# A change to a kernel

A Trainium2 kernel in raw Bass. Each change is traced through the code before it is run; then its result is given, and at the end why.

## The inputs

From the reference program:

~~~python
kernel_name = 'mk_adj_resnorm_d2_adj_r2_bc81e4'
_drawn_inputs = setup_inputs
def setup_inputs(seed: int=0):
    np.random.seed(seed)
    _w = jnp.asarray
    def _rec_inputs():
        import jax
        import jax.numpy as jnp
        _gk = jax.random.key(seed)
        x = -0.0005207 + 1.001 * jax.random.normal(jax.random.fold_in(_gk, 1), (8192, 128), jnp.float32)
        _a = jax.random.bernoulli(jax.random.fold_in(_gk, 2), 0.00195312, (8192, 8192))
        _a = jnp.logical_or(_a, jnp.swapaxes(_a, -1, -2))
        _a = jnp.logical_or(_a, jnp.eye(8192, dtype=bool))
        adj = _a.astype(jnp.int32)
        return (x, adj)
    x, adj = _rec_inputs()
    def _L0_gnn_setup():
        import jax, jax.numpy as jnp
        import numpy as np
        N = 4096
        D_IN = 128
        D_OUT = 128
        NEG_INF = -9000000000000000.0
        key = jax.random.key(seed)
        k1, k2, k3, k4 = jax.random.split(key, 4)
        node_features = jax.random.normal(k1, (N, D_IN), dtype=jnp.float32)
        adjacency_matrix = jax.random.randint(k2, (N, N), 0, 2, dtype=jnp.int32)
        W = jax.random.normal(k3, (D_OUT, D_IN), dtype=jnp.float32) / np.sqrt(D_IN)
        b_W = jnp.zeros((D_OUT,), dtype=jnp.float32)
        a_vec = jax.random.normal(k4, (2 * D_OUT,), dtype=jnp.float32) / np.sqrt(2 * D_OUT)
        b_a = jnp.zeros((1,), dtype=jnp.float32)
        return {'node_features': node_features, 'adjacency_matrix': adjacency_matrix, 'W': W, 'b_W': b_W, 'a_vec': a_vec, 'b_a': b_a}
    _L0_gnn_all = _L0_gnn_setup()
    _L0_gnn_in = {k: v for k, v in _L0_gnn_all.items() if k in ('W', 'b_W', 'a_vec', 'b_a')}
    del _L0_gnn_all
    def _L1_gnn_setup():
        import jax, jax.numpy as jnp
        import numpy as np
        N, IN_DIM, OUT_DIM = (4096, 128, 128)
        NEG_INF = -1000000000.0
        key = jax.random.key(seed)
        k1, k2, k3, k4 = jax.random.split(key, 4)
        X = jax.random.normal(k1, (N, IN_DIM), dtype=jnp.float32)
        A = jax.random.randint(k2, (N, N), 0, 2).astype(jnp.int32)
        W_fc = jax.random.normal(k3, (IN_DIM, OUT_DIM), dtype=jnp.float32) * (1.0 / np.sqrt(IN_DIM))
        b_fc = jnp.zeros((OUT_DIM,), dtype=jnp.float32)
        w_att = jax.random.normal(k4, (2 * OUT_DIM,), dtype=jnp.float32) * (1.0 / np.sqrt(2 * OUT_DIM))
        b_att = jnp.zeros((), dtype=jnp.float32)
        return {'X': X, 'A': A, 'W_fc': W_fc, 'b_fc': b_fc, 'w_att': w_att, 'b_att': b_att}
    _L1_gnn_all = _L1_gnn_setup()
    _L1_gnn_in = {k: v for k, v in _L1_gnn_all.items() if k in ('W_fc', 'b_fc', 'w_att', 'b_att')}
    del _L1_gnn_all
    return {'x': x, 'adj': adj, 'L0_gnn_W': _L0_gnn_in['W'], 'L0_gnn_b_W': _L0_gnn_in['b_W'], 'L0_gnn_a_vec': _L0_gnn_in['a_vec'], 'L0_gnn_b_a': _L0_gnn_in['b_a'], 'L1_gnn_W_fc': _L1_gnn_in['W_fc'], 'L1_gnn_b_fc': _L1_gnn_in['b_fc'], 'L1_gnn_w_att': _L1_gnn_in['w_att'], 'L1_gnn_b_att': _L1_gnn_in['b_att']}
def setup_inputs(seed=0):
    import zlib
    import numpy as np
    out = dict(_drawn_inputs(seed))
    spreads = {'L0_gnn_b_W': (0.0, 0.1), 'L1_gnn_b_fc': (0.0, 0.1)}
    factors = {}
    for name, (base, spread) in spreads.items():
        noise = np.random.default_rng([zlib.crc32(name.encode()), seed]).standard_normal(out[name].shape)
        drawn = base * np.exp(spread * noise) if base else spread * noise
        out[name] = jnp.asarray(drawn.astype(out[name].dtype))
    for name, factor in factors.items():
        out[name] = (out[name] * factor).astype(out[name].dtype)
    return out
~~~

## The kernel

This version passes the check below. Parts that the changes do not touch are left out, as marked.

~~~python
def build_two_layer_gat(nc, x, adj, w0, w0t, b0_col, b0, a12, ba, w1, b1, watt, packer, eye, out):
    import concourse.bass as bass
    from concourse import mybir
    from contextlib import ExitStack
    dt = mybir.dt
    F32, F16, F8 = dt.float32, dt.float16, dt.float8e4
    FLAG = dt.float8e3
    U8, U16, U32, I8, I32 = dt.uint8, dt.uint16, dt.uint32, dt.int8, dt.int32
    ALU, ACT, AX = mybir.AluOpType, mybir.ActivationFunctionType, mybir.AxisListType
    MAX = bass.bass_isa.ReduceOp.max
    ds = bass.ds
    P = 128
    N, D = x.shape
    TILES = N // P
    QUARTERS = 4
    CH = N // QUARTERS
    JQ = CH // P
    JH = TILES // 2
    QK = CH // (2 * P)
    WCOLS = CH // 2
    HALF = D + 1
    COLS = 2 * HALF
# ... lines 23 to 25 left out
    GJ = 8
    NG = TILES // GJ
    SLOPE = 0.2
    EPS = 1e-5
    LO = 2.0 ** 11
    TOP = 2.0 ** 25
    MASK = 0x4040
# ... lines 33 to 39 stand in the diff
    x_tiles = x.rearrange("(k p e) d -> e k p d", p=P, e=2)
    out_tiles = out.rearrange("(k p e) d -> e k p d", p=P, e=2)
    words_dram = nc.dram_tensor("words_dram", (TILES, P, WCOLS), U16, kind="Internal").ap()
    xh_dram = nc.dram_tensor("xh_dram", (TILES, P, 2 * D), F32, kind="Internal").ap()
    def row(dram, t):
        return dram[ds(t, 1)].rearrange("o p d -> p (o d)")
# ... lines 46 to 48 left out
    with ctx:
        def sb(name, shape, dtype):
            return ctx.enter_context(nc.sbuf_tensor(name, shape, dtype))
        def pb(name, shape, dtype):
            return ctx.enter_context(nc.psum_tensor(name, shape, dtype))
        def sem(name):
            return ctx.enter_context(nc.semaphore(name))
        s2_row = sb("s2_row", [P, N], F32)
        wts_pos = sb("wts_pos", [P, TILES, COLS], F16)
        wts_neg = sb("wts_neg", [P, TILES, COLS], F16)
        adj_in = sb("adj_in", [P, QUARTERS, CH], I32)
        h1_all = adj_in[:, :, :].rearrange("p q c -> p (q c)").bitcast(F32).rearrange("p (t d) -> p t d", d=D)
        present = sb("present", [P, QUARTERS, CH], U8)
        words_in = present[:, :, :].rearrange("p q c -> p (q c)").bitcast(U16).rearrange(
            "p (s w) -> p s w", w=WCOLS)
        edges = sb("edges", [P, QUARTERS, CH], U8)
        codes = sb("codes", [P, 2, CH], U8)
        words = sb("words", [P, 2, QK, P], U16)
# ... lines 67 to 73 left out
        XBUFS = 4
        acc = sb("acc", [P, 2, 2 * COLS], F32)
        early = NG // 2
        under_masks = masks[:, 1].rearrange("p a k i -> p (a k i)").bitcast(F32)
        slots_pos = [scratch[:, n % 2, :] for n in range(NG)]
        low_wts = wts_pos[:, :, :].rearrange("p t c -> p (t c)").bitcast(F32)
        slots_neg = [under_masks[:, n * GJ * D:(n + 1) * GJ * D] for n in range(early)] + [
# ... lines 81 to 88 stand in the diff
        num = scratch[:, 0, 6 * D:6 * D + HALF]
        guarded = sb("guarded", [P, HALF], F32)
        pre = scratch[:, 0, 4 * D:6 * D].rearrange("p (b d) -> p b d", b=2)
        w0_sb = sb("w0_sb", [P, D], F32)
        h_rhs = sb("h_rhs", [P, D + 2], F32)
        b0_row = sb("b0_row", [P, D], F32)
        w1_sb = sb("w1_sb", [P, D], F32)
        eye_sb = sb("eye_sb", [P, P], F32)
        rep = sb("rep", [P, P], F32)
        x1T_sb = rep
        ones = w0_sb
        b1_row = sb("b1_row", [P, D], F32)
        wdst_row = sb("wdst_row", [P, D], F32)
        mean_row = sb("mean_row", [P, HALF], F32)
        hsum = h_rhs[:, 0:D]
        a12_sb = sb("a12_sb", [P, 2], F32)
        b0_sb = sb("b0_sb", [P, 1], F32)
        dn = sb("dn", [P, 2, TILES, 2], F16)
        ba_sb = sb("ba_sb", [P, 1], F32)
        s12 = sb("s12", [P, TILES, 2], F32)
        s_dst = sb("s_dst", [P, TILES], F32)
# ... lines 110 to 113 left out
        alpha = sb("alpha", [P, TILES], F32)
        beta = sb("beta", [P, TILES], F32)
        v = sb("v", [P, 2, TILES], F32)
# ... lines 117 to 123 stand in the diff
        minus_half = sb("minus_half", [P, 1], F32)
        iszero = sb("iszero", [P, 1], F32)
        rden = sb("rden", [P, 2], F32)
# ... lines 127 to 129 left out
        rstd = sb("rstd", [P, 2], F32)
        psum = pb("psum", [P, 8, 512], F32)
# ... lines 132 to 137 stand in the diff
        const_in, eye_in, later_in = sem("const_in"), sem("eye_in"), sem("later_in")
        w0t_in, bias_in, dve_const, branch_half = sem("w0t_in"), sem("bias_in"), sem("dve_const"), sem("branch_half")
        x_in_landed = [sem(f"x_in_landed{k}") for k in range(XSLOTS)]
        small_done, h_rhs_ready = sem("small_done"), sem("h_rhs_ready")
        xT_done, xT_copied = sem("xT_done"), sem("xT_copied")
        h_done, h_added, h_out = sem("h_done"), sem("h_added"), sem("h_out")
        s2_done, s2_copied = sem("s2_done"), sem("s2_copied")
        setup = sem("setup")
        hmax_in, hmax_out = sem("hmax_in"), sem("hmax_out")
        hsum_done, h_summed = sem("hsum_done"), sem("h_summed")
        bias_ready, rows_in, rows_out, exp_out = sem("bias_ready"), sem("rows_in"), sem("rows_out"), sem("exp_out")
        scaled, s12_made = sem("scaled"), sem("s12_made")
# ... lines 150 to 152 left out
        den_step = sem("den_step")
        adj_landed = [sem(f"adj_landed{q}") for q in range(QUARTERS)]
        present_made, signs_made, branch_made = sem("present_made"), sem("signs_made"), sem("branch_made")
        edges_low, edges_high = sem("edges_low"), sem("edges_high")
        pairs_made, codes_made = sem("pairs_made"), sem("codes_made")
        words_turned = [sem("words_turned0"), sem("words_turned1")]
        words_stored = [sem("words_stored0"), sem("words_stored1")]
        shares_done = sem("shares_done")
        masks_made, acc_done, acc_copied = sem("masks_made"), sem("acc_done"), sem("acc_copied")
        x_res_landed = [sem("x_res_landed0"), sem("x_res_landed1")]
        fold, stats_made, veps_made, rstd_made = sem("fold"), sem("stats_made"), sem("veps_made"), sem("rstd_made")
        x1_made, x1T_done, x1T_copied, h1_done = sem("x1_made"), sem("x1T_done"), sem("x1T_copied"), sem("h1_done")
        h1_biased, h1_made, hsum_added = sem("h1_biased"), sem("h1_made"), sem("hsum_added")
# ... lines 166 to 173 stand in the diff
        fold1, stats1, veps1, rstd1, out_made = sem("fold1"), sem("stats1"), sem("veps1"), sem("rstd1"), sem("out_made")
        out_stored = [sem("out_stored0"), sem("out_stored1")]
        act_passed, dve_passed, pe_passed, sp_passed = sem("act_passed"), sem("dve_passed"), sem("pe_passed"), sem("sp_passed")
        block = ctx.enter_context(nc.Block())
        CONSTS = 3
        LATER = 3
        def product(engine, slot, vkind, g, src):
            return engine.tensor_tensor(
                slot.rearrange("p (j d) -> p j d", d=D), src[:, GJ * g:GJ * (g + 1), :],
                vK[:, vkind, GJ * g:GJ * (g + 1)].unsqueeze(2).to_broadcast([P, GJ, D]), ALU.mult)
        def denominator_columns(engine, wts, vkind, g):
            return engine.tensor_copy(wts[:, GJ * g:GJ * (g + 1), :].rearrange("p j (s c) -> p j s c", s=2)[:, :, :, D],
                                      dn[:, vkind, GJ * g:GJ * (g + 1), :])
        def high_half(wts, slot, g, scale):
            return nc.scalar.mul(wts[:, GJ * g:GJ * (g + 1), 0:D], slot.rearrange("p (j d) -> p j d", d=D), scale)
        def low_half(wts, vkind, slot, g):
            denominator_columns(nc.vector, wts, vkind, g)
# ... lines 191 to 203 stand in the diff
            return masks[:, 1 if isinstance(t, int) and t in (2, 3) else 0, b]
        @block.sync
        def _(sp):
            def load_x(c):
                if c >= XSLOTS:
                    sp.wait_ge(xT_done, c - XSLOTS + 1)
# ... lines 210 to 278 left out
            for t in range(1, 5):
                iteration(t)
            with sp.Fori(0, (TILES - 10) // 2) as u:
# ... lines 282 to 289 stand in the diff
                             xh_dram[GJ * g:GJ * (g + 1), :, D:2 * D].rearrange("t p d -> p t d")).then_inc(
                    h1_in[g], 16)
            def load_words(t, b, first=False):
                if not first:
                    sp.wait_ge(any_made, t - 1)
                sp.dma_start(words_in[:, b, :], row(words_dram, t)).then_inc(words_landed[b], 16)
            def load_x1(t, b, first=False):
                if first:
                    sp.wait_ge(fold, STEPS0 * (TILES - 1 + b))
                else:
                    sp.wait_ge(fold1, STEPS1 * (t - 1))
                sp.dma_start(x_res[:, b, :], xh_dram[ds(t, 1), :, 0:D].rearrange(
                    "o p d -> p (o d)")).then_inc(x1_landed[b], 16)
# ... lines 303 to 326 stand in the diff
                    load_words(t + 2, b)
                    load_x1(t, b)
                    store_out(b, u)
            for b in range(2):
                load_x1(TILES - 2 + b, b)
                store_out(b, JH - 2)
# ... lines 333 to 337 left out
        def _(act):
# ... lines 339 to 434 left out
            def iteration(n, u=0, last=False):
                copy_acc(n - 1, u)
                if n == 3:
                    copy_x1T(0)
                if n >= 4:
                    copy_x1T(n - 2, u)
                if not last:
                    make_present(0, n + 3, u)
                    if n == 3:
                        copy_x1T(1)
                    make_present(1, n + 3, u)
                    make_signs(2, n + 3, u)
                    make_present(2, n + 3, u)
                    make_signs(3, n + 3, u)
                    make_present(3, n + 3, u)
            for t in range(1, 5):
                iteration(t)
# ... lines 452 to 487 stand in the diff
            nc.vector.memset(minus_half[:, :], -0.5)
            nc.vector.memset(eps[:, :], EPS)
# ... lines 490 to 492 left out
            nc.vector.tensor_tensor(cst[:, 8:9], small_ps[:, 2:3], ba_sb[:, 0:1], ALU.add).then_inc(h_rhs_ready, 1)
# ... lines 494 to 560 left out
            def step(ins):
                steps[0] += 1
                ins.then_inc(setup, 1)
                dve.wait_ge(setup, steps[0])
# ... lines 565 to 578 left out
            def scales(layer_done):
                step(nc.vector.tensor_scalar(cst[:, 5:6], cst[:, 1:2], 1e-30, None, ALU.max))
                step(nc.vector.tensor_scalar(cst[:, 5:6].bitcast(I32), cst[:, 5:6].bitcast(I32), 0x7F800000,
                                             None, ALU.bitwise_and))
                step(nc.vector.reciprocal(cst[:, 6:7], cst[:, 5:6]))
                nc.vector.tensor_scalar(cst[:, 8:9], cst[:, 6:7], 1.0 / N, None, ALU.mult)
                step(nc.vector.tensor_scalar(cst[:, 7:8], cst[:, 6:7], TOP, None, ALU.mult))
            def scaled_v(kinds):
                if 1 in kinds:
                    nc.vector.tensor_scalar(vK[:, 1, :], v[:, 1, :], cst[:, 7:8], None, ALU.mult)
                else:
                    nc.vector.tensor_scalar(vK[:, 1, :], v[:, 0, :], cst[:, 7:8], 1.0 / LO, ALU.mult, ALU.mult)
                nc.vector.tensor_scalar(vK[:, 0, :], v[:, 0, :], cst[:, 7:8], None, ALU.mult).then_inc(scaled, 1)
            def scaled_denominators(kinds):
                for kind in kinds:
                    nc.vector.tensor_scalar(vD[:, kind, :], v[:, kind, :], TOP, None, ALU.mult).then_inc(den_step, 1)
                den_steps[0] += len(kinds)
                dve.wait_ge(den_step, den_steps[0])
            def denominators(kinds):
                for kind in kinds:
                    nc.vector.tensor_scalar(dn[:, kind, :, 0], vD[:, kind, :], 1.0 / LO, None, ALU.mult).then_inc(den_step, 1)
                dve.wait_ge(den_step, den_steps[0] + len(kinds))
                for kind in kinds:
                    nc.vector.scalar_tensor_tensor(dn[:, kind, :, 1], dn[:, kind, :, 0], -LO, vD[:, kind, :],
                                                   ALU.mult, ALU.add).then_inc(den_step, 1)
                den_steps[0] += 2 * len(kinds)
                dve.wait_ge(den_step, den_steps[0])
# ... lines 606 to 611 left out
            def unpack(src, dst, odd):
                for q in range(QUARTERS):
                    last = unpack_quarter(src, dst, odd, q)
                return last
            def make_masks(n, u=0):
                t, b = 2 * u + n, n % 2
                dve.wait_ge(words_turned[b], 16 * (u + n // 2 + 1))
                if n == 2:
                    for q in range(QUARTERS - 1, -1, -1):
                        dve.wait_ge(shares_done, 2 * (QUARTERS - q))
                        for kind in range(2):
                            last = unpack_quarter(words[:, b], masks[:, b, kind], 1 - kind, q)
                    last.then_inc(masks_made, 1)
                    return
                if n > 2:
                    dve.wait_ge(acc_done, t - 1)
                unpack(words[:, b], masks[:, b, 1], 0)
                unpack(words[:, b], masks[:, b, 0], 1).then_inc(masks_made, 1)
            den_steps = [0]
# ... lines 631 to 655 stand in the diff
                chained(nc.vector.bn_stats(bn[:, :], pre[:, b, :]))
                dve.sem_inc(dve_passed, 1)
                nc.vector.bn_aggr(mv[:, b, :], bn[:, :]).then_inc(stats, 1)
            def normalise(t, b, ready, made, stored, nth):
# ... lines 660 to 662 left out
                nc.vector.tensor_scalar(xh[:, b, 0:D], pre[:, b, :], mv[:, b, 0:1], rstd[:, b:b + 1],
                                        ALU.subtract, ALU.mult).then_inc(made, 1)
            def finish_h1(n, u=0):
                t, b = 2 * u + n, n % 2
                dve.wait_ge(h1_done, t + 1)
                if n:
# ... lines 669 to 678 stand in the diff
                    dve.wait_ge(lo_pos, n - 1)
                product(nc.vector, slots_pos[n], 0, g, h_all).then_inc(y_pos, 1)
                if n in neg_on_dve:
                    if n >= early + 2:
                        dve.wait_ge(lo_neg, n - 1)
                    product(nc.vector, slots_neg[n], 1, g, h_all).then_inc(y_neg_dve, 1)
# ... lines 685 to 690 left out
            for n in range(NG):
# ... lines 692 to 704 left out
                if n in (2, 4, 7):
                    make_edges_low((2, 4, 7).index(n) + 1)
                if n == 5:
                    dve.wait_ge(lo_neg, early)
                    make_masks(1)
                dve.wait_ge(hi_pos, n + 1)
# ... lines 711 to 736 stand in the diff
                iteration(t)
# ... lines 738 to 791 stand in the diff
                for k in range(2):
                    iteration1(2 * u + k + 3, 1 - k, u + 2, 16 * u + 48)
            iteration1(TILES - 1, 1, JH, None, last=True)
            iteration1(TILES, 0, JH, None, last=True)
        @block.gpsimd
        def _(pool):
            pool.wait_ge(hmax_in, CHUNKS + 1)
            nc.gpsimd.partition_all_reduce(cst[:, 0:2], cst[:, 0:2], P, MAX).then_inc(hmax_out, 1)
            def inverse_std(t, b, made, veps_s, done):
                pool.wait_ge(made, t + 1)
                nc.gpsimd.tensor_tensor(veps[:, :], mv[:, b, 1:2], eps[:, :], ALU.add).then_inc(veps_s, 1)
                pool.wait_ge(veps_s, t + 1)
                nc.gpsimd.tensor_tensor(rstd[:, b:b + 1], veps[:, :], minus_half[:, :], ALU.pow).then_inc(done, 1)
            def add_h(t, b):
                pool.wait_ge(h1_made, t + 1)
                nc.gpsimd.tensor_tensor(hsum[:, :], hsum[:, :], xh[:, b, D:2 * D], ALU.add).then_inc(hsum_added, 1)
# ... lines 808 to 813 stand in the diff
                    inverse_std(t, 1 - k, stats_made, veps_made, rstd_made)
                    add_h(t - 1, k)
# ... lines 816 to 837 stand in the diff
        @block.tensor
        def _(pe):
# ... lines 840 to 883 left out
            def multiply(t, b, jobs=()):
# ... lines 885 to 887 left out
                for j in range(TILES):
                    n, j = j, TILES - 1 - j
                    for kind, wts in ((1, wts_neg), (0, wts_pos)):
                        last = nc.tensor.matmul(acc_ps[b][kind][:, 0:COLS], stationary(masks[:, b, kind], j),
# ... lines 892 to 895 left out
                last.then_inc(acc_done, 1)
            def transpose_x1(t, b):
                pe.wait_ge(x1_made, t + 1)
                nc.tensor.transpose(x1T_ps[:, 0:P], xh[:, b, 0:D], eye_sb[:, :]).then_inc(x1T_done, 1)
            def make_h1(t, older=True):
                pe.wait_ge(x1T_copied, t + 1)
# ... lines 902 to 907 stand in the diff
                if n == 3:
                    jobs += [(2, lambda: transpose_x1(0, 0)), (8, lambda: make_h1(0, older=False)),
# ... lines 910 to 917 stand in the diff
            pe.wait_ge(h_rhs_ready, 4)
            for j in range(TILES - 1, -1, -1):
                last = nc.tensor.matmul(mean_ps[:, 0:D], ones[:, :], h_all[:, j, :], start=(j == TILES - 1),
                                        stop=(j == 0))
                if j % GJ == 0:
# ... lines 923 to 931 left out
            beside = {5: (0, 1, 2), 6: (3, 4, 5), 7: (6, 7)}
            pe.wait_ge(masks_made, 1)
            for n in range(NG):
# ... lines 935 to 937 left out
                if n == NG - 1:
                    pe.wait_ge(shares_done, NG)
                    pe.sem_inc(acc_done, 1)
                for m in beside.get(n, ()):
                    if m == 0:
# ... lines 943 to 980 stand in the diff
                    multiply1(2 * u + b, b)
def kernel(x, adj, L0_gnn_W, L0_gnn_b_W, L0_gnn_a_vec, L0_gnn_b_a, L1_gnn_W_fc, L1_gnn_b_fc, L1_gnn_w_att,
# ... lines 983 to 1000 left out
    ins = [nc.dram_tensor(name, a.shape, mybir.dt.from_np(a.dtype), kind="ExternalInput").ap()
# ... lines 1002 to 1005 left out
~~~

## The check

Each version is built for the chip and then run in the instruction-level simulator with its race detector on. The run must end, and the outputs must be finite and agree with the reference within bounds. A version can fail by a data race, a semaphore race, a deadlock, NaN or inf, wrong values, a read of memory that it has not written, or a refusal by the build. The simulator fills memory that was never written with NaN and refuses most reads of bytes that still belong to an earlier tile.

## Change 1, to the kernel above

~~~diff
--- before.py
+++ after.py
@@ -33,7 +33,7 @@
     NEG_BYTE = 31
     POS_BITS = 0x20202020
     STEPS0 = 8
-    STEPS1 = 7
+    STEPS1 = 8
     adj_v = adj.rearrange("(k p e) (q c) -> e k p q c", p=P, e=2, q=QUARTERS)
     x_chunks = x.rearrange("(c k p e) d -> c p k (e d)", k=XT // 2, p=P, e=2)
     XSLOTS = 4
@@ -81,8 +81,14 @@
             (low_wts[:, 0:GJ * D], acc[:, :, :].rearrange("p b c -> p (b c)")[:, 0:GJ * D])[n % 2]
             for n in range(early, NG)]
         neg_on_dve = (0, 3, 6)
-        slots1 = [wts_neg[:, :, :].rearrange("p t c -> p (t c)").bitcast(F32)[:, g * GJ * D:(g + 1) * GJ * D]
-                  for g in range(NG)]
+        FIRST = NG - 1
+        TA = GJ * FIRST
+        wts_first = s2_row[:, :].bitcast(F16)[:, 0:TA * COLS].rearrange("p (t c) -> p t c", c=COLS)
+        flat_edges = edges[:, :, :].rearrange("p q c -> p (q c)").bitcast(F32)
+        flat_present = present[:, :, :].rearrange("p q c -> p (q c)").bitcast(F32)
+        slots1 = (flat_edges[:, 0:GJ * D], flat_edges[:, GJ * D:2 * GJ * D], flat_present[:, GJ * D:2 * GJ * D],
+                  codes[:, :, :].rearrange("p b c -> p (b c)").bitcast(F32))
+        y1_on_dve = (0, 1)
         x_res = sb("x_res", [P, 2, D], F32)
         xh = scratch[:, 0, 0:4 * D].rearrange("p (b d) -> p b d", b=2)
         total = scratch[:, 1, 0:COLS]
@@ -117,7 +123,9 @@
         vK = sb("vK", [P, 2, TILES], F32)
         vD = guarded[:, 0:2 * TILES].rearrange("p (k t) -> p k t", k=2)
         chunk_max = sb("chunk_max", [P, CHUNKS], F32)
-        hmax_t = sb("hmax_t", [P, TILES], F32)
+        top = sb("top", [P, 4], F32)
+        k1 = sb("k1", [P, 8], F32)
+        scale_first = sb("scale_first", [P, 1], F32)
         cst = sb("cst", [P, 10], F32)
         sig_bias = sb("sig_bias", [P, 1], F32)
         eps = sb("eps", [P, 1], F32)
@@ -132,6 +140,8 @@
         bank = [psum[:, i, :] for i in range(8)]
         acc_ps = [(bank[0], bank[1]), (bank[2], bank[3])]
         x1T_ps, h1_ps = bank[6], bank[7]
+        top_ps, square_ps = bank[5][:, 0:P], bank[4]
+        acc1_ps = [(bank[0], bank[1]), (bank[2], bank[3]), (bank[4], bank[5])]
         xT_ps, s2_ps, small_ps, mean_ps = bank[0:2], bank[6:8], bank[7], bank[5]
         def h_ps(b):
             return psum[:, 2 + 2 * b:4 + 2 * b, 0:2 * (D + 2)].rearrange("p n (k c) -> p n k c", c=D + 2)
@@ -166,8 +176,9 @@
         xh_stored = [sem("xh_stored0"), sem("xh_stored1")]
         h1_in = [sem(f"h1_in{g}") for g in range(NG)]
         max1_in, max1_out = sem("max1_in"), sem("max1_out")
-        y1, hi1, lo1 = sem("y1"), sem("hi1"), sem("lo1")
-        y1_pool, left1, lo1_pool = sem("y1_pool"), sem("left1"), sem("lo1_pool")
+        y1_dve, y1_act, hi1, lo1 = sem("y1_dve"), sem("y1_act"), sem("hi1"), sem("lo1")
+        shifted, scale_made = sem("shifted"), sem("scale_made")
+        squared, squares_summed, k1_in, k1_out = sem("squared"), sem("squares_summed"), sem("k1_in"), sem("k1_out")
         words_landed = [sem("words_landed0"), sem("words_landed1")]
         any_made, masks1_made, acc1_done, acc1_copied = sem("any_made"), sem("masks1_made"), sem("acc1_done"), sem("acc1_copied")
         x1_landed = [sem("x1_landed0"), sem("x1_landed1")]
@@ -191,13 +202,6 @@
             return nc.vector.scalar_tensor_tensor(
                 wts[:, GJ * g:GJ * (g + 1), HALF:HALF + D], wts[:, GJ * g:GJ * (g + 1), 0:D], -LO,
                 slot.rearrange("p (j d) -> p j d", d=D), ALU.mult, ALU.add)
-        def left_over(wts, slot, g):
-            blocks = slot.rearrange("p (j d) -> p j d", d=D)
-            return nc.gpsimd.tensor_tensor(blocks, blocks, wts[:, GJ * g:GJ * (g + 1), 0:D], ALU.subtract)
-        def low_from_left_over(wts, slot, g):
-            return nc.scalar.mul(wts[:, GJ * g:GJ * (g + 1), HALF:HALF + D], slot.rearrange("p (j d) -> p j d", d=D), LO)
-        pool_groups = [g for g in range(NG) if g % 3 == 2 or g == NG - 1]
-        dve_groups = [g for g in range(NG) if g not in pool_groups]
         def stationary(mask, j):
             return mask[:, j // 2, :].rearrange("p (i e) -> p i e", e=2)[:, :, j % 2].bitcast(F8)
         def mask1(t, b):
@@ -282,8 +286,8 @@
                 for k in range(2):
                     iteration(k + 5, u)
             iteration(TILES - 5)
-            for t in range(TILES - 4, TILES):
-                iteration(t, fed=False, turned=t + 2 < TILES, stored=t + 1 < TILES)
+            for t in range(TILES - 4, TILES - 2):
+                iteration(t, fed=False)
             sp.wait_ge(present_made, 4 * TILES)
             def load_h1(g):
                 sp.dma_start(h1_all[:, GJ * g:GJ * (g + 1), :],
@@ -303,24 +307,26 @@
             def store_out(b, u):
                 sp.wait_ge(out_made, 2 * u + b + 1)
                 sp.dma_start(node_rows(out_tiles, b, u), xh[:, b, 0:D]).then_inc(out_stored[b], 16)
-            for b in range(2):
-                sp.wait_ge(words_stored[b], 16 * JH)
+            for g in range(FIRST):
+                load_h1(g)
+            iteration(TILES - 2, fed=False, turned=False)
             sp.wait_ge(edges_high, TILES)
             for t in range(2):
+                sp.wait_ge(words_stored[t], 16 * JH)
                 load_words(t, t, first=True)
-            sp.wait_ge(xh_stored[0], 16 * (JH - 1))
-            sp.wait_ge(xh_stored[1], 16 * (JH - 1))
-            for g in range(NG - 1):
-                load_h1(g)
+            iteration(TILES - 1, fed=False, turned=False, stored=False)
+            for b in range(2):
+                sp.wait_ge(xh_stored[b], 16 * (JH - 1))
+            sp.dma_start(h1_all[:, TA:TILES - 2, :],
+                         xh_dram[TA:TILES - 2, :, D:2 * D].rearrange("t p d -> p t d")).then_inc(h1_in[FIRST], 16)
+            load_x1(0, 0, first=True)
+            load_words(2, 0)
+            load_words(3, 1)
             for t in range(TILES - 2, TILES):
                 store_xh(t)
             for b in range(2):
                 sp.wait_ge(xh_stored[b], 16 * JH)
-            load_h1(NG - 1)
-            for t in range(2):
-                load_x1(t, t, first=True)
-            for t in (0, 1):
-                load_words(t + 2, t)
+            load_x1(1, 1, first=True)
             with sp.Fori(0, (TILES - 4) // 2) as u:
                 for b in range(2):
                     t = 2 * u + b + 2
@@ -452,36 +458,59 @@
             with act.Fori(0, (TILES - 8) // 2) as u:
                 for k in range(2):
                     iteration(k + 5, u)
-            for t in range(TILES - 3, TILES):
-                iteration(t, last=True)
+            def high_first(g):
+                if g == 0:
+                    act.wait_ge(branch_made, TILES)
+                if g in y1_on_dve:
+                    act.wait_ge(y1_dve, g + 1)
+                else:
+                    act.wait_ge(h1_in[g], 16)
+                    if g >= len(slots1):
+                        act.wait_ge(lo1, g - len(slots1) + 1)
+                    slot = slots1[g % len(slots1)].rearrange("p (j d) -> p j d", d=D)
+                    for j in range(GJ):
+                        last = nc.scalar.mul(slot[:, j, :], h1_all[:, GJ * g + j, :],
+                                             vK[:, 0, GJ * g + j:GJ * g + j + 1])
+                    last.then_inc(y1_act, 1)
+                    act.wait_ge(y1_act, g - len(y1_on_dve) + 1)
+                high_half(wts_first, slots1[g % len(slots1)], g, 1.0 / LO).then_inc(hi1, 1)
+            iteration(TILES - 3, last=True)
+            act.wait_ge(shifted, 1)
+            nc.scalar.activation(v[:, 0, 0:TA], s_dst[:, 0:TA], ACT.Exp, bias=top[:, 1:2]).then_inc(exp_out, 1)
+            for g in y1_on_dve:
+                high_first(g)
+            act.wait_ge(scaled, 2)
+            act.wait_ge(words_turned[1], 16 * JH)
+            high_first(2)
+            iteration(TILES - 2, last=True)
+            high_first(3)
+            high_first(4)
+            iteration(TILES - 1, last=True)
+            high_first(5)
             copy_x1T(TILES - 2)
+            high_first(6)
             copy_acc(TILES - 1)
             copy_x1T(TILES - 1)
-            act.wait_ge(max1_out, 3)
-            nc.scalar.activation(v[:, 0, :], s_dst[:, :], ACT.Exp, bias=cst[:, 3:4]).then_inc(exp_out, 1)
-            def lo_half1(g):
-                act.wait_ge(left1, pool_groups.index(g) + 1)
-                low_from_left_over(wts_pos, slots1[g], g).then_inc(lo1_pool, 1)
-            for g in range(NG):
-                if g in pool_groups:
-                    act.wait_ge(y1_pool, pool_groups.index(g) + 1)
-                    high_half(wts_pos, slots1[g], g, 1.0).then_inc(hi1, 1)
-                else:
-                    act.wait_ge(y1, dve_groups.index(g) + 1)
-                    high_half(wts_pos, slots1[g], g, 1.0 / LO).then_inc(hi1, 1)
-                if g - 1 in pool_groups:
-                    lo_half1(g - 1)
-            lo_half1(NG - 1)
-            def copy_acc1(t, b, older=True):
+            act.wait_ge(shifted, 2)
+            nc.scalar.activation(v[:, 0, TA:TILES], s_dst[:, TA:TILES], ACT.Exp, bias=top[:, 3:4]).then_inc(exp_out, 1)
+            nc.scalar.activation(scale_first[:, :], top[:, 0:1], ACT.Exp, bias=top[:, 3:4]).then_inc(scale_made, 1)
+            act.wait_ge(y1_dve, len(y1_on_dve) + 1)
+            high_half(wts_neg, slots1[0], FIRST, 1.0 / LO).then_inc(hi1, 1)
+            def copy_acc1(n, u=0):
+                t, b = 2 * u + n, n % 2
                 act.wait_ge(acc1_done, t + 1)
-                if older:
+                if n == 0:
+                    act.wait_ge(scale_made, 1)
+                if n >= 2:
                     act.wait_ge(fold1, STEPS1 * (t - 2) + 1)
-                nc.scalar.copy(acc[:, b, 0:COLS], acc_ps[b][0][:, 0:COLS]).then_inc(acc1_copied, 1)
-            copy_acc1(0, 0, older=False)
-            copy_acc1(1, 1, older=False)
-            with act.Fori(1, JH) as u:
-                for b in range(2):
-                    copy_acc1(2 * u + b, b)
+                first, rest = acc1_ps[2 if n == 2 else b]
+                nc.scalar.mul(acc[:, b, 0:COLS], first[:, 0:COLS], scale_first[:, 0:1])
+                nc.scalar.copy(acc[:, b, COLS:2 * COLS], rest[:, 0:COLS]).then_inc(acc1_copied, 1)
+            for t in range(4):
+                copy_acc1(t)
+            with act.Fori(0, (TILES - 4) // 2) as u:
+                for k in range(2):
+                    copy_acc1(k + 4, u)
         @block.vector
         def _(dve):
             nc.vector.memset(sig_bias[:, :], -32.0).then_inc(dve_const, 1)
@@ -631,25 +660,23 @@
             scales(0)
             dve.wait_ge(exp_out, 1)
             scaled_v((0, 1))
-            def fold_tile(done, t, b, two_branches, copied, landed, nth, stats):
+            def fold_tile(done, t, b, descale, copied, landed, nth, stats):
                 n = [0]
-                count = STEPS0 if two_branches else STEPS1
+                count = STEPS0
                 def chained(ins):
                     n[0] += 1
                     ins.then_inc(done, 1)
                     dve.wait_ge(done, count * t + n[0])
                 dve.wait_ge(copied, t + 1)
-                src = acc[:, b, 0:COLS]
-                if two_branches:
-                    chained(nc.vector.tensor_tensor(total[:, :], acc[:, b, 0:COLS], acc[:, b, COLS:2 * COLS], ALU.add))
-                    src = total[:, :]
+                chained(nc.vector.tensor_tensor(total[:, :], acc[:, b, 0:COLS], acc[:, b, COLS:2 * COLS], ALU.add))
+                src = total[:, :]
                 chained(nc.vector.scalar_tensor_tensor(num[:, :], src[:, HALF:COLS], 1.0 / LO, src[:, 0:HALF],
                                                        ALU.mult, ALU.add))
                 chained(nc.vector.tensor_scalar(iszero[:, :], num[:, D:HALF], 0.0, None, ALU.is_equal))
                 chained(nc.vector.scalar_tensor_tensor(guarded[:, :], mean_row[:, :], iszero[:, 0:1], num[:, :],
                                                        ALU.mult, ALU.add))
                 chained(nc.vector.reciprocal(rden[:, 0:1], guarded[:, D:HALF]))
-                chained(nc.vector.tensor_scalar(rden[:, 1:2], rden[:, 0:1], cst[:, 5:6], None, ALU.mult))
+                chained(nc.vector.tensor_scalar(rden[:, 1:2], rden[:, 0:1], descale, None, ALU.mult))
                 dve.wait_ge(landed, nth)
                 chained(nc.vector.scalar_tensor_tensor(pre[:, b, :], guarded[:, 0:D], rden[:, 1:2], x_res[:, b, :],
                                                        ALU.mult, ALU.add))
@@ -669,10 +696,10 @@
                     dve.wait_ge(hsum_added, t)
                 nc.vector.tensor_tensor(xh[:, b, D:2 * D], h1_ps[:, 0:D], b1_row[:, :], ALU.add).then_inc(h1_biased, 1)
                 dve.wait_ge(h1_biased, t + 1)
+                if n >= TILES - 2:
+                    nc.vector.tensor_tensor(h1_all[:, n, :], h1_ps[:, 0:D], b1_row[:, :], ALU.add)
                 nc.vector.scalar_tensor_tensor(num[:, 0:D], xh[:, b, D:2 * D], 1.0, wdst_row[:, :], ALU.mult,
-                                               ALU.mult, accum_out=s_dst[:, ds(t, 1)])
-                nc.vector.tensor_reduce(hmax_t[:, ds(t, 1)], xh[:, b, D:2 * D], AX.X, ALU.max,
-                                        apply_absolute_value=True).then_inc(h1_made, 1)
+                                               ALU.mult, accum_out=s_dst[:, ds(t, 1)]).then_inc(h1_made, 1)
             def products(n):
                 g = NG - 1 - n
                 if n >= 2:
@@ -711,26 +738,83 @@
                 low_half(wts_pos, 0, slots_pos[n], g).then_inc(lo_pos, 1)
                 dve.wait_ge(hi_neg, n + 1)
                 low_half(wts_neg, 1, slots_neg[n], g).then_inc(lo_neg, 1)
+            dve.wait_ge(later_in, 16 * LATER)
+            nc.vector.tensor_tensor(b0_row[:, :], w1_sb[:, :], w1_sb[:, :], ALU.mult).then_inc(squared, 1)
             dve.wait_ge(hsum_done, 1)
             nc.vector.memset(mean_row[:, D:HALF], 1.0)
             step(nc.vector.tensor_scalar(mean_row[:, 0:D], mean_ps[:, 0:D], cst[:, 8:9], None, ALU.mult))
-            def iteration(n, u=0, masked=True, coded=True, branched=True):
+            def bound_features():
+                dve.wait_ge(squares_summed, 1)
+                step(nc.vector.tensor_reduce(k1[:, 4:5], square_ps[:, 0:D], AX.X, ALU.max))
+                nc.vector.tensor_scalar(k1[:, 4:5], k1[:, 4:5], float(D), 1e-30, ALU.mult, ALU.max).then_inc(k1_in, 1)
+                nc.vector.tensor_reduce(k1[:, 6:7], b1_row[:, :], AX.X, ALU.max, apply_absolute_value=True)
+            def scale_features():
+                dve.wait_ge(k1_out, 1)
+                step(nc.vector.scalar_tensor_tensor(k1[:, 7:8], k1[:, 5:6], k1[:, 4:5], k1[:, 6:7], ALU.mult, ALU.add))
+                step(nc.vector.tensor_scalar(k1[:, 0:1].bitcast(I32), k1[:, 7:8].bitcast(I32), 0x7F800000,
+                                             None, ALU.bitwise_and))
+                step(nc.vector.reciprocal(k1[:, 1:2], k1[:, 0:1]))
+                nc.vector.tensor_scalar(k1[:, 3:4], k1[:, 1:2], 1.0 / N, None, ALU.mult)
+                step(nc.vector.tensor_scalar(k1[:, 2:3], k1[:, 1:2], TOP, None, ALU.mult))
+            def largest(nth, last):
+                dve.wait_ge(h1_made, last)
+                nc.vector.tensor_reduce(top[:, 2:3], s_dst[:, 0:last], AX.X, ALU.max).then_inc(max1_in, 1)
+            def shift(nth):
+                dve.wait_ge(max1_out, nth)
+                at = 2 * nth - 2
+                step(nc.vector.tensor_reduce(top[:, at:at + 1], top_ps, AX.X, ALU.max))
+                nc.vector.tensor_scalar(top[:, at + 1:at + 2], top[:, at:at + 1], -1.0, None, ALU.mult).then_inc(
+                    shifted, 1)
+            def scaled_v1(first, last):
+                nc.vector.tensor_scalar(vK[:, 0, first:last], v[:, 0, first:last], k1[:, 2:3], None, ALU.mult).then_inc(
+                    scaled, 1)
+            def denominators1(first, last):
+                step(nc.vector.tensor_scalar(vD[:, 0, first:last], v[:, 0, first:last], TOP, None, ALU.mult))
+                step(nc.vector.tensor_scalar(dn[:, 0, first:last, 0], vD[:, 0, first:last], 1.0 / LO, None, ALU.mult))
+                step(nc.vector.scalar_tensor_tensor(dn[:, 0, first:last, 1], dn[:, 0, first:last, 0], -LO,
+                                                    vD[:, 0, first:last], ALU.mult, ALU.add))
+            def product1(g):
+                dve.wait_ge(h1_in[g], 16)
+                product(nc.vector, slots1[0 if g == FIRST else g], 0, g, h1_all).then_inc(y1_dve, 1)
+            def low1(g):
+                dve.wait_ge(hi1, g + 1)
+                low_half(wts_neg if g == FIRST else wts_first, 0, slots1[0 if g == FIRST else g % len(slots1)],
+                         g).then_inc(lo1, 1)
+            def join_words1(t, b, nth):
+                dve.wait_ge(words_landed[b], nth)
+                flat = words[:, b].rearrange("p k i -> p (k i)")
+                nc.vector.scalar_tensor_tensor(flat, words_in[:, b, :], 1, words_in[:, b, :],
+                                               ALU.logical_shift_right, ALU.bitwise_or).then_inc(any_made, 1)
+            def unpack1(t, b, older=False):
+                dve.wait_ge(any_made, t + 1)
+                if older:
+                    dve.wait_ge(acc1_done, t - 1)
+                unpack(words[:, b], mask1(t, b), 0).then_inc(masks1_made, 1)
+            def iteration(n, u=0, masked=True, coded=True, branched=True, beside=(), after=()):
                 t = 2 * u + n
                 if masked:
                     make_masks(n + 1, u)
+                if n == 2:
+                    bound_features()
                 if n == 3:
                     finish_h1(0)
                 if coded:
                     make_edges_high(n + 2, u)
                     make_codes(n + 2, u)
-                fold_tile(fold, t - 1, 1 - n % 2, True, acc_copied, x_res_landed[(n - 1) % 2],
+                fold_tile(fold, t - 1, 1 - n % 2, cst[:, 5:6], acc_copied, x_res_landed[(n - 1) % 2],
                           16 * (u + (n - 1) // 2 + 1), stats_made)
+                for job in after:
+                    job()
                 if branched:
                     make_branch(n + 3, u)
                 if n >= 3:
                     finish_h1(n - 2, u)
+                for job in beside:
+                    job()
                 normalise(t - 1, 1 - n % 2, rstd_made, x1_made, xh_stored[(n - 1) % 2],
                           16 * (u + (n - 1) // 2) if n >= 3 else None)
+                if n == 2:
+                    scale_features()
                 if branched:
                     make_edges_low(n + 3, u)
             for t in range(1, 5):
@@ -738,54 +822,51 @@
             with dve.Fori(0, (TILES - 8) // 2) as u:
                 for k in range(2):
                     iteration(k + 5, u)
-            iteration(TILES - 3, branched=False)
-            iteration(TILES - 2, coded=False, branched=False)
-            iteration(TILES - 1, masked=False, coded=False, branched=False)
+            iteration(TILES - 3, branched=False, after=(lambda: largest(1, TA),))
+            shift(1)
+            dve.wait_ge(signs_made, 2 * TILES)
+            dve.wait_ge(exp_out, 2)
+            scaled_v1(0, TA)
+            dve.wait_ge(scaled, 2)
+            product1(0)
+            product1(1)
+            denominators1(0, TA)
+            low1(0)
+            iteration(TILES - 2, coded=False, branched=False, after=(lambda: low1(1), lambda: low1(2)))
+            dve.wait_ge(acc_done, TILES - 1)
+            def masks1_first(t):
+                join_words1(t, t, 16)
+                unpack1(t, t)
+            iteration(TILES - 1, masked=False, coded=False, branched=False,
+                      after=(lambda: masks1_first(0),), beside=(lambda: low1(3),))
+            masks1_first(1)
+            low1(4)
             finish_h1(TILES - 2)
-            def make_masks1(t, b, older=True, nth=None):
-                dve.wait_ge(words_landed[b], nth)
-                flat = words[:, b].rearrange("p k i -> p (k i)")
-                nc.vector.scalar_tensor_tensor(flat, words_in[:, b, :], 1, words_in[:, b, :],
-                                               ALU.logical_shift_right, ALU.bitwise_or).then_inc(any_made, 1)
-                dve.wait_ge(any_made, t + 1)
-                if older:
-                    dve.wait_ge(acc1_done, t - 1)
-                elif t < 2:
-                    dve.wait_ge(acc_done, TILES - 1)
-                unpack(words[:, b], mask1(t, b), 0).then_inc(masks1_made, 1)
-            make_masks1(0, 0, older=False, nth=16)
-            make_masks1(1, 1, older=False, nth=16)
-            fold_tile(fold, TILES - 1, 1, True, acc_copied, x_res_landed[1], 16 * JH, stats_made)
+            low1(5)
+            low1(6)
+            fold_tile(fold, TILES - 1, 1, cst[:, 5:6], acc_copied, x_res_landed[1], 16 * JH, stats_made)
+            join_words1(2, 0, 32)
             normalise(TILES - 1, 1, rstd_made, x1_made, xh_stored[1], 16 * (JH - 1))
+            unpack1(2, 0)
             finish_h1(TILES - 1)
-            dve.wait_ge(h1_made, TILES)
-            nc.vector.tensor_reduce(cst[:, 0:1], s_dst[:, :], AX.X, ALU.max)
-            nc.vector.tensor_reduce(cst[:, 1:2], hmax_t[:, :], AX.X, ALU.max).then_inc(max1_in, 1)
-            dve.wait_ge(max1_out, 1)
-            nc.vector.tensor_scalar(cst[:, 3:4], cst[:, 0:1], -1.0, None, ALU.mult).then_inc(max1_out, 2)
-            scales(1)
-            dve.wait_ge(exp_out, 2)
-            scaled_v((0,))
-            scaled_denominators((0,))
-            dve.wait_ge(scaled, 2)
-            def low1(g):
-                dve.wait_ge(hi1, g + 1)
-                low_half(wts_pos, 0, slots1[g], g).then_inc(lo1, 1)
-            for n, g in enumerate(dve_groups):
-                dve.wait_ge(h1_in[g], 16)
-                product(nc.vector, slots1[g], 0, g, h1_all).then_inc(y1, 1)
-                if n == 0:
-                    denominators((0,))
-                if n:
-                    low1(dve_groups[n - 1])
-            low1(dve_groups[-1])
+            largest(2, TILES)
+            shift(2)
+            dve.wait_ge(exp_out, 3)
+            scaled_v1(TA, TILES)
+            dve.wait_ge(scaled, 3)
+            product1(FIRST)
+            denominators1(TA, TILES)
+            low1(FIRST)
             dve.wait_ge(hsum_done, 2)
-            nc.vector.tensor_scalar(mean_row[:, 0:D], h1_ps[:, 0:D], cst[:, 8:9], None, ALU.mult)
+            nc.vector.tensor_scalar(mean_row[:, 0:D], h1_ps[:, 0:D], k1[:, 3:4], None, ALU.mult)
             def iteration1(t, b, nth, nth_w, last=False, older=True):
-                if not last:
-                    make_masks1(t + 1, 1 - b, older=not isinstance(t, int) or t > 2, nth=nth_w)
-                fold_tile(fold1, t - 1, 1 - b, False, acc1_copied, x1_landed[1 - b], 16 * nth, stats1)
+                if not last and (not isinstance(t, int) or t > 1):
+                    join_words1(t + 1, 1 - b, nth_w)
+                    unpack1(t + 1, 1 - b, older=not isinstance(t, int) or t > 2)
+                fold_tile(fold1, t - 1, 1 - b, k1[:, 0:1], acc1_copied, x1_landed[1 - b], 16 * nth, stats1)
                 normalise(t - 1, 1 - b, rstd1, out_made, out_stored[1 - b], 16 * (nth - 1) if older else None)
+            for b in range(2):
+                dve.wait_ge(xh_stored[b], 16 * JH)
             iteration1(1, 1, 1, 32, older=False)
             iteration1(2, 0, 1, 32, older=False)
             with dve.Fori(0, (TILES - 4) // 2) as u:
@@ -808,6 +889,8 @@
             pool.wait_ge(hsum_done, 1)
             nc.gpsimd.memset(hsum[:, :], 0.0)
             inverse_std(0, 0, stats_made, veps_made, rstd_made)
+            pool.wait_ge(k1_in, 1)
+            nc.gpsimd.tensor_tensor(k1[:, 5:6], k1[:, 4:5], minus_half[:, :], ALU.pow).then_inc(k1_out, 1)
             with pool.Fori(0, (TILES - 2) // 2) as u:
                 for k in range(2):
                     t = 2 * u + k + 1
@@ -816,22 +899,6 @@
             inverse_std(TILES - 1, 1, stats_made, veps_made, rstd_made)
             add_h(TILES - 2, 0)
             add_h(TILES - 1, 1)
-            pool.wait_ge(max1_in, 1)
-            nc.gpsimd.partition_all_reduce(cst[:, 0:2], cst[:, 0:2], P, MAX).then_inc(max1_out, 1)
-            pool.wait_ge(den_step, 7)
-            def subtract1(n):
-                g = pool_groups[n]
-                pool.wait_ge(hi1, g + 1)
-                denominator_columns(nc.gpsimd, wts_pos, 0, g)
-                left_over(wts_pos, slots1[g], g).then_inc(left1, 1)
-            for n, g in enumerate(pool_groups):
-                pool.wait_ge(h1_in[g], 16)
-                product(nc.gpsimd, slots1[g], 1, g, h1_all).then_inc(y1_pool, 1)
-                if n == 1:
-                    pool.wait_ge(den_step, 9)
-                if n:
-                    subtract1(n - 1)
-            subtract1(len(pool_groups) - 1)
             with pool.Fori(0, JH) as u:
                 for b in range(2):
                     inverse_std(2 * u + b, b, stats1, veps1, rstd1)
@@ -902,6 +969,9 @@
                 if older:
                     pe.wait_ge(h1_made, t)
                 nc.tensor.matmul(h1_ps[:, 0:D], x1T_sb[:, :], w1_sb[:, :], start=True, stop=True).then_inc(h1_done, 1)
+            def turn_top(nth):
+                pe.wait_ge(max1_in, nth)
+                nc.tensor.transpose(top_ps, top[:, 2:3].to_broadcast([P, P]), eye_sb[:, :]).then_inc(max1_out, 1)
             def iteration(n, u=0):
                 t, b = 2 * u + n, n % 2
                 jobs = []
@@ -910,8 +980,10 @@
                              (16, lambda: transpose_x1(1, 1)), (30, lambda: make_h1(1))]
                 if n >= 4:
                     jobs += [(6, lambda: transpose_x1(t - 2, b)), (24, lambda: make_h1(t - 2))]
+                if n == TILES - 3:
+                    jobs.append((46, lambda: turn_top(1)))
                 if n == TILES - 1:
-                    jobs += [(48, lambda: transpose_x1(t - 1, 1 - b)), (60, lambda: make_h1(t - 1))]
+                    jobs += [(46, lambda: transpose_x1(t - 1, 1 - b)), (56, lambda: make_h1(t - 1))]
                 multiply(t, b, jobs)
             pe.wait_ge(later_in, 16 * LATER)
             pe.wait_ge(h_out, CHUNKS)
@@ -943,38 +1015,48 @@
                         pe.wait_ge(masks_made, 2)
                     done = share(1, m)
             done.then_inc(acc_done, 1)
+            pe.wait_ge(squared, 1)
+            nc.tensor.matmul(square_ps[:, 0:D], ones[:, :], b0_row[:, :], start=True, stop=True).then_inc(squares_summed, 1)
             for t in range(2, 5):
                 iteration(t)
-            with pe.Fori(0, (TILES - 6) // 2) as u:
+            with pe.Fori(0, (TILES - 8) // 2) as u:
                 for k in range(2):
                     iteration(k + 5, u)
+            iteration(TILES - 3)
+            iteration(TILES - 2)
             iteration(TILES - 1)
-            transpose_x1(TILES - 1, 1)
-            make_h1(TILES - 1)
-            pe.wait_ge(hsum_added, TILES)
-            pe.wait_ge(h1_made, TILES)
-            nc.tensor.matmul(h1_ps[:, 0:D], ones[:, :], hsum[:, :], start=True, stop=True).then_inc(hsum_done, 1)
-            pe.wait_ge(masks1_made, 2)
-            for g in range(NG):
-                if g in pool_groups:
-                    pe.wait_ge(lo1_pool, pool_groups.index(g) + 1)
-                else:
-                    pe.wait_ge(lo1, dve_groups.index(g) + 1)
-                for b in range(2):
-                    for j in range(GJ * g, GJ * (g + 1)):
-                        done = nc.tensor.matmul(acc_ps[b][0][:, 0:COLS], stationary(mask1(b, b), j),
-                                                wts_pos[:, j, :], start=(j == 0), stop=(j == TILES - 1))
-                    if g == NG - 1:
-                        done.then_inc(acc1_done, 1)
+            def add_mean():
+                pe.wait_ge(hsum_added, TILES)
+                pe.wait_ge(h1_made, TILES)
+                nc.tensor.matmul(h1_ps[:, 0:D], ones[:, :], hsum[:, :], start=True, stop=True).then_inc(hsum_done, 1)
+            def group1(to, mask, wts, g, first, last):
+                for j in range(GJ * g, GJ * (g + 1)):
+                    done = nc.tensor.matmul(to[:, 0:COLS], stationary(mask, j), wts[:, j, :],
+                                            start=(j == GJ * first), stop=(j == GJ * last + GJ - 1))
+                return done
+            between = {(0, 6): lambda: transpose_x1(TILES - 1, 1), (1, 1): lambda: make_h1(TILES - 1),
+                       (1, 3): lambda: turn_top(2), (2, 3): add_mean}
+            for t in range(3):
+                pe.wait_ge(masks1_made, t + 1)
+                if t < 2:
+                    pe.wait_ge(acc_copied, TILES - 1 + t)
+                for g in range(FIRST):
+                    if (t, g) in between:
+                        between[t, g]()
+                    if t == 0:
+                        pe.wait_ge(lo1, g + 1)
+                    group1(acc1_ps[t][0], mask1(t, t % 2), wts_first, g, 0, FIRST - 1)
+            pe.wait_ge(lo1, NG)
+            for t in range(3):
+                group1(acc1_ps[t][1], mask1(t, t % 2), wts_neg, FIRST, FIRST, FIRST).then_inc(acc1_done, 1)
             def multiply1(t, b):
                 pe.wait_ge(masks1_made, t + 1)
                 pe.wait_ge(acc1_copied, t - 1)
                 pe.sem_inc(pe_passed, 1)
-                for j in range(TILES):
-                    last = nc.tensor.matmul(acc_ps[b][0][:, 0:COLS], stationary(mask1(t, b), j),
-                                            wts_pos[:, j, :], start=(j == 0), stop=(j == TILES - 1))
-                last.then_inc(acc1_done, 1)
-            multiply1(2, 0)
+                for g in range(NG):
+                    done = group1(acc1_ps[b][g // FIRST], mask1(t, b), wts_neg if g == FIRST else wts_first, g,
+                                  FIRST if g == FIRST else 0, FIRST if g == FIRST else FIRST - 1)
+                done.then_inc(acc1_done, 1)
             multiply1(3, 1)
             with pe.Fori(2, JH) as u:
                 for b in range(2):
~~~

### Trace

1. Hunks in order.
- STEPS1 goes 7→8.
- slots1 becomes four slots over edges, present and codes; wts_first lies over s2_row.
- hmax_t goes; top, k1, scale_first arrive.
- top_ps is bank 5, square_ps bank 4, acc1_ps adds banks (4,5).
- Semaphores y1_dve, y1_act, shifted, scale_made, squared, squares_summed, k1_in, k1_out arrive.
- The Pool split helpers go.
- SP loads h1 groups 0..6 early, then tiles 56..61, with words and x1 reordered.
- ACT gets high_first and a two-part copy_acc1.
- DVE gets the k1 bound, the shifts, product1/low1, split masks, and writes of h1_all 62 and 63.
- Pool gets one pow and loses its layer-1 products.
- PE gets turn_top, the square matmul, and groups 0..6 before group 7.

2. Sizes. TILES=64, NG=8, FIRST=7, TA=56. wts_first needs 56·258=14448 fp16; s2_row holds 16384. edges is 8192 B, two slots of 4096 B. present's upper 4096 B is slot 2; words_in[:,0:2] is its lower 4096 B. codes is 4096 B, slot 3. The new small tiles add 52 B and 256 B go away. Sizes close.

3. Fold count. total, num, iszero, guarded, reciprocal, descale, pre, bn_stats make 8, equal to both constants. copy_acc1 waits `fold1, STEPS1*(t-2)+1`, after total has read acc.

4. Does load_h1(6) read tiles 48..55 before they are stored? The explicit xh_stored wait comes later now. SP's iteration body is left out. The later load of tiles up to 61 after iteration(63), and store_xh(62), store_xh(63) after that, imply iteration t stores tile t-2. SP iteration(61) then stores tile 59, whose data needs DVE past normalise(59), which waited xh_stored[1] at 16·29 (odd tiles to 57); normalise(58) had waited for even tiles to 56. So 48..55 have landed, if the store waits h1_made as it should. adj_in's readers end at `present_made, 4 * TILES`.

5. Slot overwrites. product1(0) writes edges after iteration(61), which made codes 63, and after `signs_made, 2 * TILES`. ACT writes present's upper half at g=2, after y1_dve was seen, hence after DVE's last present read. codes at g=3: `words_turned[1], 16 * JH` covers tile 63; tile 62's turn was awaited by DVE make_masks(62) before y1_dve. s2_row: `branch_made, TILES` precedes the first high write, and the sign reads are covered by `signs_made, 2 * TILES`, which DVE waits for before y1_dve. Reuse: g=4,5,6 wait lo1 1,2,3; FIRST reuses slot 0 after low1(4). No overlap remains.

6. largest(1) waits h1_made 56, already past 58. turn_top(1) sits at job 46 of PE tile 61; DVE reaches largest after fold_tile(60), which needs acc_copied 61. make_h1(59), needed by finish_h1(59), is job 24, earlier. No cycle. Then shifted 1, exp_out 2, scaled 2. ACT takes g=0,1 from y1_dve and waits scaled 2 before reading vK.

7. ACT against DVE. low1(0) needs hi1 1. In iteration(62), low1(1) and low1(2) need hi1 3, given before ACT iteration(62); h1_in[2] was loaded before SP iteration(62). ACT high_first(3), (4) need lo1 1, then copy_acc(62) feeds fold_tile(62). low1(3) needs hi1 4 and low1(4) hi1 5, both earlier on ACT. high_first(5) needs lo1 2, then copy_x1T(62) feeds make_h1(62) and finish_h1(62). high_first(6) needs lo1 3, then copy_acc(63). Closed.

8. SP against DVE. masks1_first(0) needs words_landed[0]=16, issued before SP iteration(63), whose store of 61 needs finish_h1(61) after it. load_words(2,0) waits any_made 1 and load_words(3,1) any_made 2, both before store_xh(62) asks for h1_made 63. join_words1(2) wants 32: supplied. load_x1(0) waits fold 504, tile 62's last step. Word waits in the loop are 16u+48; tile 4 is the third load, 48. Closed.

9. Masks. Tiles 0,1 use masks[:,0]; DVE waits acc_done 63, tile 62 finished. Tile 2 uses masks[:,1,0] after fold_tile(63), which implies tile 63 was multiplied. Tile 3 uses masks[:,1,1], free. Tile 4 waits acc1_done 3; a middle tile t waits t-1, its predecessor in the slot being t-2.

10. PE. Bank 0 waits acc_copied 63, bank 2 waits 64. At (0,6) transpose_x1(63) needs normalise(63), after low1(6), not after anything PE still owes. (1,1) needs x1T_copied 64; (1,3) needs max1_in 2 after finish_h1(63); unpack1(2), needed by t=2, precedes it. (2,3) needs hsum_added 64; Pool runs inverse_std(63) then both adds. lo1 8 follows y1_dve 3 and hi1 8. No cycle.

11. Banks 4 and 5. The squares are read in DVE iteration(2); bank 4 is next written by tile 2. top_ps is read by shift(2) before lo1 8, and only then is bank 5 accumulated. The Trainium skill's PSUM page says a first matmul clears the written bits of its whole bank; each open group here owns its bank, with start at j=0 and j=56. multiply1(3) waits acc1_copied 2, (4) waits 3. acc1_done is 1,2,3 after the joint part, matching copy_acc1.

12. Is h1_all 62,63 ready for product1(FIRST)? DMA fills 56..61; DVE adds 62,63 itself, and largest waits h1_made 64 raised behind those writes. Disjoint bytes. The PSUM source is protected because make_h1(63) and then add_mean wait h1_made.

13. Numbers. turn_top gives every row all partitions' maxima. scale_first=exp(m1−m)≤1, and first·scale+rest is the full sum. Bound: normalised rows have norm² ≤128, so |h1| ≤ sqrt(128·max column norm²)+max|b1|; k1[4]·k1[4]^−0.5 gives the root. The power of two is within a factor 2, so hi < 2^15, inside fp16. Descale k1[:,0:1] and mean factor k1[:,3:4] agree with k1[:,2:3].

14. k1 chain. PE squares before tile 2 after `squared`; DVE raises it before hsum_done's wait. Pool's pow lies before inverse_std(1), and k1_in precedes fold(1). k1[6] has many waited steps before its read. b0_row's setup readers are left out, but all products from h_all are finished by then.

15. Operand legality. ACT mul by a [P,1] operand matches the scale form; Exp bias is [P,1]. The fp32 transpose with a stride-0 column keeps dim 0 stepping one row. Pool touches only SBUF.

16. Forecast: nothing failed. The riskiest new access is load_h1 without its own xh_stored wait, closed by `normalise(..., xh_stored[(n - 1) % 2], ...)` ahead of h1_made, with SP's body unseen. A pass is expected, with doubt left for hidden lines.

Verdict before the run: it passes the check (chance of passing: 80 in 100).

### Result

The version passed the check. It also gave the right result on a Trainium2 chip.

## Why change 1 passed

A near version failed with a data race:

~~~text
PsumBankConflict: PSUM bank conflict (core 0): PE WRITE(psum) and the earlier DVE READ(psum) both use PSUM bank 6, partitions 0-31, and nothing orders them: the earlier instruction is DVE instruction #1692 and engine PE is only synchronized with DVE instructions through #1691.
Prior Instruction I-1909 : DVE TensorReduce wait:S[max1_out]>=1 out=[dt.float32@top_set:[[4, 128], [1, 1]]] in=[dt.float32@psum_set+3328:[[4096, 128], [1, 128]]] op=AluOpType.max axis=AxisListType.X  update:S[setup]++1
[cut]
~~~

From that version to this one:

~~~diff
--- before.py
+++ after.py
@@ -141,5 +141,5 @@
         acc_ps = [(bank[0], bank[1]), (bank[2], bank[3])]
         x1T_ps, h1_ps = bank[6], bank[7]
-        top_ps, square_ps = bank[6][:, 2 * P:3 * P], bank[4]
+        top_ps, square_ps = bank[5][:, 0:P], bank[4]
         acc1_ps = [(bank[0], bank[1]), (bank[2], bank[3]), (bank[4], bank[5])]
         xT_ps, s2_ps, small_ps, mean_ps = bank[0:2], bank[6:8], bank[7], bank[5]
@@ -321,4 +321,6 @@
                          xh_dram[TA:TILES - 2, :, D:2 * D].rearrange("t p d -> p t d")).then_inc(h1_in[FIRST], 16)
             load_x1(0, 0, first=True)
+            load_words(2, 0)
+            load_words(3, 1)
             for t in range(TILES - 2, TILES):
                 store_xh(t)
@@ -326,6 +328,4 @@
                 sp.wait_ge(xh_stored[b], 16 * JH)
             load_x1(1, 1, first=True)
-            for t in (0, 1):
-                load_words(t + 2, t)
             with sp.Fori(0, (TILES - 4) // 2) as u:
                 for b in range(2):
@@ -866,4 +866,6 @@
                 fold_tile(fold1, t - 1, 1 - b, k1[:, 0:1], acc1_copied, x1_landed[1 - b], 16 * nth, stats1)
                 normalise(t - 1, 1 - b, rstd1, out_made, out_stored[1 - b], 16 * (nth - 1) if older else None)
+            for b in range(2):
+                dve.wait_ge(xh_stored[b], 16 * JH)
             iteration1(1, 1, 1, 32, older=False)
             iteration1(2, 0, 1, 32, older=False)
~~~

The easiest break is `shift(1)`, whose TensorReduce reads `top_ps` while PE goes on to tile 62. There job 6, `transpose_x1(60)`, writes bank 6 after only `pe.wait_ge(x1_made, t + 1)`. DVE raised that count in `normalise(60)`, ahead of `shift(1)`, so it cannot cover the later read.

In the near version `top_ps` was `bank[6][:, 2 * P:3 * P]`. The message shows the `max1_out>=1` reduce reading bank 6, with PE synchronized one DVE instruction short of it. It does not name the PE writer; likely it is that transpose. Disjoint columns do not help: the PSUM page makes the conflict one of bank and quadrant.

`bank[5][:, 0:P]` removes the shared bank. Its next writer, `turn_top(2)`, waits `max1_in` 2, which DVE raises after `shift(1)`. The group-7 matmul into bank 5 follows `lo1` 8, after `shift(2)`.

Two more edits matter (not run separately). With words loaded only after `xh_stored` reached `16 * JH`, `join_words1(2, 0, 32)` would likely wait on a store that needs the later `finish_h1(63)`. The added `dve.wait_ge(xh_stored[b], 16 * JH)` keeps layer 1's `normalise(0)` from overwriting `xh` under the store of tile 62. `load_x1(0)` precedes that store in both versions; in the near version `words_landed` for tile 2 came only after SP's `xh_stored` waits, and moving the word loads took that order away.

The trace in hindsight. The forecast was right. Step 11 comes nearest to the deciding risk: it gives bank 5 its own use and orders `shift(2)` before the accumulation. It leaves out `shift(1)`, the read that raced in the near version, and does not mention the transposes into bank 6. Step 8 correctly closes the word-load order. No step examines the new DVE waits on `xh_stored` before `iteration1(1)`, which guard `xh`. Step 4 rests on SP's left-out body, step 14 on left-out readers of `b0_row`. The pass shows that no race or deadlock was found there in the simulator, and the separate chip run gave the right result.

To carry over. When a small PSUM result moves into a bank with other users, check that the next TensorE write to that bank waits on something raised after the last read, even where the columns differ. When loads are moved ahead of stores, check again which waits the old order supplied to the shared buffer.
